# A change to a kernel

A Trainium2 kernel in raw Bass. Each change is traced through the code before it is run; then its result is given, and at the end why.

## The inputs

The reference program's inputs, by name, type and shape:

~~~text
x: float32 [8, 256, 256]
ctx_1024: float32 [8, 256, 256]
mask_BxSxS2_ff1: float32 [8, 256, 256]
mask_BxS2_ff1: float32 [8, 256]
L0_xattn_W_k: float32 [256, 256]
L0_xattn_b_k: float32 [256]
L0_xattn_W_o: float32 [256, 256]
L0_xattn_b_o: float32 [256]
L0_ffn_ln_scale: float32 [256]
L0_ffn_ln_bias: float32 [256]
L0_ffn_gate_w: float32 [8, 256]
L0_ffn_Wg: float32 [8, 256, 512]
L0_ffn_Wu: float32 [8, 256, 512]
L0_ffn_Wd: float32 [8, 512, 256]
L0_ffn_sWg: float32 [256, 512]
L0_ffn_sWu: float32 [256, 512]
L0_ffn_sWd: float32 [512, 256]
~~~

## The kernel

This version passes the check below. Parts that the changes do not touch are left out, as marked.

~~~python
from contextlib import ExitStack
import concourse.bass as bass
from concourse import mybir
from concourse.alu_op_type import AluOpType as ALU
ACT = mybir.ActivationFunctionType
AX = mybir.AxisListType
F32 = mybir.dt.float32
F16 = mybir.dt.float16
BF16 = mybir.dt.bfloat16
I32 = mybir.dt.int32
U32 = mybir.dt.uint32
P = 128
B, S, D = 8, 256, 256
QT = S // P
DC = D // P
T = B * QT
N = B * S
E, TOP_K = 8, 2
I = 512
IC = I // P
CH = D * I // P
ET = N * TOP_K // P + E - 1
ROW = D + 2
LN_EPS = 1e-5
EPS = 1e-5
TINY = 2.0 ** -64
MASKED = -1e30
SX, SW, SG, SH = 2.0 ** 8, 2.0 ** 6, 2.0 ** 8, 4.0
CHUNKS_A = 8
FIRST_CHUNKS = 3
def at_least(eng, sem, count):
    if not (isinstance(count, int) and count <= 0):
        eng.wait_ge(sem, count)
def alone(eng, passed):
    eng.sem_inc(passed, 1)
def xattn_moe_kernel(nc, x, ctx_kd, ctx_dk, cell_mask, seq_mask, wk_t, wo_t, b_o, cols, experts, dispatch, out):
    with ExitStack() as stack:
        def sb(name, shape, dt=F32):
            return stack.enter_context(nc.sbuf_tensor(name, shape, dt))
        def sem(name):
            return stack.enter_context(nc.semaphore(name))
        bank = [stack.enter_context(nc.psum_tensor(f"bank{i}", [P, 512], F32)) for i in range(8)]
        w_hi = sb("w_hi", [P, 3 * (E + 1) * CH], F16)
        w_lo = sb("w_lo", [P, 3 * (E + 1) * CH], F16)
        stage = [sb(f"stage{i}", [P, CH]) for i in range(2)]
        wk = sb("wk", [P, DC, D])
        wo = sb("wo", [P, DC, D])
        bo = sb("bo", [P, D])
        col = sb("col", [P, DC, 3 + E])
# ... lines 50 to 55 left out
        before = sb("before", [P, P], BF16)
# ... lines 57 to 60 left out
        rows = sb("rows", [P, T, ROW])
        xt_hi = sb("xt_hi", [P, T, DC, P], F16)
        xt_lo = sb("xt_lo", [P, T, DC, P], F16)
        mv3 = sb("mv3", [P, T, 2])
        work = sb("work", [P, 15 * 512])
        slot = [work[:, i * 512:(i + 1) * 512] for i in range(15)]
        def two(ap):
            return ap.rearrange("p (t d) -> p t d", t=2)
        x_in = [two(slot[0]), two(slot[1])]
# ... lines 70 to 77 left out
        pad_row = rows[:, T - 1, :]
# ... lines 79 to 92 left out
        h_hi = slot[6].bitcast(F16)[:, 0:I]
        h_lo = slot[6].bitcast(F16)[:, I:2 * I]
        xe_hi = [slot[7].bitcast(F16)[:, i * D:(i + 1) * D].rearrange("p (c t) -> p c t", c=DC) for i in range(2)]
        xe_lo = [slot[7].bitcast(F16)[:, (2 + i) * D:(3 + i) * D].rearrange("p (c t) -> p c t", c=DC) for i in range(2)]
        y = [slot[8 + i // 2][:, (i % 2) * D:(i % 2 + 1) * D] for i in range(4)]
        tok = sb("tok", [P, 4], U32)
        def et(i):
            return slot[10 + i // 4][:, (i % 4) * P:(i % 4 + 1) * P].rearrange("p (e t) -> p e t", e=E)
        def by_tile(ap):
            return ap.rearrange("p e t -> p t e")
        logit, eq, one1, one2, tmp, expo, cols_incl, offs, zero_first = [et(i) for i in range(9)]
# ... lines 104 to 106 left out
        sg_c = sb("sg_c", [P, 2, E])
# ... lines 108 to 111 left out
        te_cmp = slot[13][0:1, 0:ET * E].rearrange("p (i e) -> p i e", e=E)
        te_f = slot[13][0:1, 320:320 + 2 * ET].rearrange("p (a i) -> p a i", a=2)
        te = sb("te", [1, ET], I32)
        consts_in = sem("consts_in")
        x_loaded = [sem(f"x_loaded{i}") for i in range(2)]
        kd_loaded = [sem(f"kd_loaded{i}") for i in range(2)]
        dk_loaded = [sem(f"dk_loaded{i}") for i in range(2)]
# ... lines 119 to 122 left out
        pads_written = sem("pads_written")
# ... lines 124 to 129 left out
        gb_summed, gb_copied = sem("gb_summed"), sem("gb_copied")
# ... lines 131 to 143 left out
        xf_ready, st3_ready, mv3_ready, txf_done, xhi_ready, xlo_ready, lg_done = (
            sem("xf_ready"), sem("st3_ready"), sem("mv3_ready"), sem("txf_done"), sem("xhi_ready"),
            sem("xlo_ready"), sem("lg_done"))
        whi_ready, wlo_ready = sem("whi_ready"), sem("wlo_ready")
# ... lines 148 to 152 left out
        g_done, u_done, act_ready, h_ready, th_done, hhi_ready, hlo_ready, d_done, y_ready = (
            sem("g_done"), sem("u_done"), sem("act_ready"), sem("h_ready"), sem("th_done"), sem("hhi_ready"),
            sem("hlo_ready"), sem("d_done"), sem("y_ready"))
# ... lines 156 to 160 left out
        disp_v = dispatch.rearrange("(i p) r -> i p r", p=P)
        out_v = out.rearrange("(t p) d -> t p d", p=P)
        def ix(ap, i):
            return ap[bass.ds(i, 1)].rearrange("o p t d -> (o p) t d") if len(ap.shape) == 4 else \
                ap[bass.ds(i, 1)].rearrange("o p d -> (o p) d")
        block = stack.enter_context(nc.Block())
        @block.sync
        def _(sp):
            def load_x(b, q):
                at_least(sp, xln_ready, b - 1)
                at_least(sp, xb_ready, b - 1)
                sp.dma_start(x_in[q], ix(x_v, b)).then_inc(x_loaded[q], 16)
            def load_dk(b, q):
                at_least(sp, k_done, b - 1)
                sp.dma_start(c_dk[q], ix(dk_v, b)).then_inc(dk_loaded[q], 16)
            def load_kd(b, q):
                at_least(sp, a_done, b - 1)
                sp.dma_start(c_kd[q], ix(kd_v, b)).then_inc(kd_loaded[q], 16)
            def load_mask(b, q):
                at_least(sp, logm_ready, b - 1)
                sp.dma_start(cm[q], ix(cm_v, b)).then_inc(cm_loaded[q], 16)
            def load_seq(b):
                at_least(sp, seqm_ready, b)
                sp.dma_start(sm[:, :], seq_mask[bass.ds(b, 1), :].to_broadcast([P, S])).then_inc(sm_loaded, 16)
            def load_chunk(c, q):
                at_least(sp, wlo_ready, c - 1)
                sp.dma_start(stage[q][:, :], experts[bass.ds(c, 1)].rearrange("o p d -> (o p) d")
                             ).then_inc(w_loaded[q], 16)
            load_x(0, 0)
            sp.dma_start(wk[:, :, :], wk_t.rearrange("(c p) q -> p c q", p=P)).then_inc(consts_in, 16)
            sp.dma_start(col[:, :, :], cols).then_inc(consts_in, 16)
            sp.dma_start(bo[:, :], b_o.to_broadcast([P, D])).then_inc(consts_in, 16)
            load_dk(0, 0)
            load_mask(0, 0)
            load_seq(0)
            load_x(1, 1)
            load_kd(0, 0)
            sp.dma_start(wo[:, :, :], wo_t.rearrange("(c p) o -> p c o", p=P)).then_inc(consts_in, 16)
            load_chunk(0, 0)
            load_chunk(1, 1)
            load_dk(1, 1)
            load_mask(1, 1)
            load_kd(1, 1)
            load_chunk(2, 0)
            sp.wait_ge(consts_made, 3)
            third = ET // 3
            for i in range(3):
                sp.dma_start(disp_v[i * third:(i + 1) * third].rearrange("i p r -> p i r"),
                             pad_row.rearrange("p (o r) -> p o r", o=1).to_broadcast([P, third, ROW])
                             ).then_inc(pads_written, 16)
            sp.dma_start(out_v[T], rows[:, T - 1, 0:D]).then_inc(pads_written, 16)
            def loads(b, q):
                if not isinstance(b, int) or b + 2 < B:
                    load_x(b + 2, q)
                if not isinstance(b, int) or 1 <= b < B - 1:
                    load_dk(b + 1, 1 - q)
                    load_mask(b + 1, 1 - q)
                load_chunk(b + FIRST_CHUNKS, 1 - q)
                if not isinstance(b, int) or b + 1 < B:
                    load_seq(b + 1)
                if not isinstance(b, int) or 1 <= b < B - 1:
                    load_kd(b + 1, 1 - q)
            loads(0, 0)
            loads(1, 1)
            with sp.Fori(0, (B - 2 - 2) // 2) as turn:
                b = sp.snap(turn * 2 + 2)
                loads(b, 0)
                loads(b + 1, 1)
            loads(B - 2, 0)
            loads(B - 1, 1)
            def store_shared(s, q):
                sp.wait_ge(y_ready, s + 1)
                sp.dma_start(ix(out_v, s), y[q]).then_inc(shared_stored[q], 16)
            c0 = FIRST_CHUNKS + CHUNKS_A
            load_chunk(c0, c0 % 2)
# ... lines 236 to 245 left out
            def load_rows(i, q):
                at_least(sp, h_ready, i + T - 3)
                sp.dma_start(xg[q], ix(disp_v, i)).then_inc(xg_loaded[q], 16)
            store_shared(T - 3, (T - 3) % 2)
            for i in range(2):
# ... lines 251 to 264 left out
        def _(pool):
            pool.sem_inc(row_ready, 1)
            pool.memset(tiny[:, :], TINY).then_inc(consts_made, 1)
            pool.memset(pad_row, 0.0).then_inc(tri_zero, 1)
            pool.wait_ge(tri_zero, 1)
            pool.iota(rows[:, T - 1, D + 1:D + 2].bitcast(I32), pattern=[[1, 1]], base=N, channel_multiplier=1
# ... lines 271 to 275 left out
            def residual(b, q):
                pool.wait_ge(x_loaded[q], 8 * (b - q) + 16)
                pool.tensor_tensor(x1[:, bass.ds(b * QT, QT), :], x_in[q],
                                   bo[:, :].rearrange("p (o d) -> p o d", o=1).to_broadcast([P, QT, D]), ALU.add
                                   ).then_inc(xb_ready, 1)
            def keep_row(c):
                pool.wait_ge(xf_ready, c + 1)
                pool.tensor_copy(rows[:, bass.ds(c * QT, QT), 0:D], xf).then_inc(row_ready, 1)
            def masks(b, q):
                pool.wait_ge(logm_made, b + 1)
                alone(pool, pool_passed)
                pool.tensor_scalar(cm[q], cm[q], 0.0, MASKED, ALU.is_le, ALU.mult).then_inc(pen_ready, 1)
                pool.wait_ge(seqm_ready, b + 1)
                pool.wait_ge(pen_ready, b + 1)
                pool.tensor_tensor(log_m[:, :, :], log_m[:, :, :], cm[q], ALU.add).then_inc(pen_added, 1)
                pool.wait_ge(pen_added, b + 1)
                pool.tensor_tensor(log_m[:, :, :], log_m[:, :, :],
                                   sm_log[:, :].rearrange("p (o k) -> p o k", o=1).to_broadcast([P, QT, S]), ALU.add
                                   ).then_inc(logm_ready, 1)
            pool.wait_ge(consts_in, 64)
            residual(0, 0)
            pool.memset(ones, 1.0).then_inc(consts_made, 1)
            pool.memset(ones_b[:, :], 1.0).then_inc(consts_made, 1)
# ... lines 299 to 304 left out
            pool.iota(desc[:, :, :], pattern=[[-1, E], [0, T]], base=E, channel_multiplier=0,
                      allow_small_or_imprecise_dtypes=True).then_inc(consts_made, 1)
            pool.iota(tile_no[:, :, :], pattern=[[1, ET], [0, E]], base=0, channel_multiplier=0,
                      allow_small_or_imprecise_dtypes=True).then_inc(consts_made, 1)
            residual(2, 0)
            masks(1, 1)
# ... lines 311 to 321 left out
            masks(B - 1, 1)
            keep_row(B - 3)
            keep_row(B - 2)
            pool.wait_ge(pads_written, 64)
            pool.iota(rows[:, :, D + 1:D + 2].bitcast(I32), pattern=[[P, T], [1, 1]], base=0, channel_multiplier=1
                      ).then_inc(consts_made, 1)
            keep_row(B - 1)
# ... lines 329 to 331 left out
            for k in range(TOP_K):
                pool.wait_ge(w_ready, k + 1)
                for t in range(T):
                    pool.indirect_dma_start(dispatch, bass.IndirectOffsetOnAxis(pos[k][:, t:t + 1], 0),
                                            rows[:, t, :], None).then_inc(rows_sent[k], 16)
            for i in range(2):
                pool.wait_ge(shared_stored[i], 16 * T // 2)
# ... lines 339 to 349 left out
            for i in range(ET - 2, ET):
                add_rows(i, i % 4)
            pool.wait_ge(added, 16 * ET)
        @block.scalar
        def _(act):
            act.preload_act_table_set("natural_log_exp_and_others")
            def split_hi(c, q):
                act.wait_ge(w_loaded[q], 8 * (c - q) + 16)
                act.activation(w_hi[:, bass.ds(c * CH, CH)], stage[q][:, :], ACT.Copy, scale=SW
                               ).then_inc(whi_ready, 1)
            def rough_rstd(n, a, z_):
                act.wait_ge(ve_ready, n)
                act.activation(r0[:, a:z_], ve[:, a:z_], ACT.Ln).then_inc(ln_ready, 1)
                act.wait_ge(ln_ready, n)
                act.activation(r0[:, a:z_], r0[:, a:z_], ACT.Exp, scale=-0.5).then_inc(r0_ready, 1)
            def exps(c, q):
                act.wait_ge(max_ready, c + 1)
                for t in range(QT):
                    e = act.activation(p[:, t, :], p[:, t, :], ACT.Exp, bias=nmax[:, t:t + 1],
                                       accum_out=sums[q][:, t:t + 1])
                e.then_inc(p_ready, 1)
            def k_out(b):
                act.wait_ge(k_done, b + 1)
                for m in range(DC):
                    e = act.activation(k_t[:, m, :], two(bank[1][:, :])[:, m, :], ACT.Identity, bias=col[:, m, 2:3])
                e.then_inc(kt_ready, 1)
            def x_out(b):
                act.wait_ge(tx_done, b + 1)
                act.activation(x_t, two(bank[0][:, :]), ACT.Copy).then_inc(xt_ready, 1)
            def p_out(c):
                act.wait_ge(tp_done, c + 1)
                act.activation(p_t, two(bank[3][:, :]), ACT.Copy).then_inc(pt_ready, 1)
            def a_out(c):
                act.wait_ge(a_done, c + 1)
                act.activation(a_t, two(bank[4][:, :]), ACT.Copy).then_inc(at_ready, 1)
            def xf_hi(c):
                act.wait_ge(txf_done, c + 1)
                act.activation(xt_hi[:, bass.ds(c * QT, QT), :, :],
                               bank[6][:, :].rearrange("p (t c q) -> p t c q", t=QT, c=DC), ACT.Copy, scale=SX
                               ).then_inc(xhi_ready, 1)
# ... lines 390 to 395 left out
                act.activation(sm_log[:, :], sm[:, :], ACT.Ln, bias=tiny[:, :]).then_inc(logm_made, 1)
            act.wait_ge(consts_made, 3)
            rough_rstd(1, 2, 4)
            split_hi(0, 0)
            def step(b, q):
                reg = not isinstance(b, int)
                if reg or 3 <= b:
                    xf_hi(b - 3)
                if reg or b < B:
                    logs(b, q)
                if reg or 1 <= b <= B:
                    exps(b - 1, 1 - q)
                if reg or 1 <= b <= CHUNKS_A:
                    split_hi(b + FIRST_CHUNKS - 1, q)
                if reg or b < B + 2:
                    rough_rstd(b + 2, 0 if reg or b >= 2 else 2, 4 if reg or b + 1 < B else 2)
                if reg or 1 <= b <= B:
                    p_out(b - 1)
                if reg or b < B:
                    x_out(b)
                    k_out(b)
                if reg or 1 <= b <= B:
                    a_out(b - 1)
            step(0, 0)
            split_hi(1, 1)
            split_hi(2, 0)
            step(1, 1)
            step(2, 0)
            with act.Fori(0, (B - 1 - 3) // 2) as turn:
# ... lines 425 to 436 left out
            def silu(n, q):
                act.wait_ge(g_done, n + 1)
                at_least(act, h_ready, n)
                act.activation(g_act, bank[2 * q][:, :], ACT.Silu, scale=1.0 / (SX * SW)).then_inc(act_ready, 1)
            def h_out(n):
                act.wait_ge(th_done, n + 1)
                at_least(act, d_done, n)
                act.activation(h_hi, bank[4][:, :], ACT.Copy).then_inc(hhi_ready, 1)
            def xe_out(i, q):
                act.wait_ge(tg_done, i + 1)
                act.activation(xe_hi[q], bank[6][:, 0:D].rearrange("p (c t) -> p c t", c=DC), ACT.Copy, scale=SX
                               ).then_inc(ghi_ready, 1)
            def y_out(n, r):
                act.wait_ge(d_done, n + 1)
                at_least(act, added, 16 * (n - T - 3))
                act.activation(y[r], bank[5][:, 0:D], ACT.Copy, scale=1.0 / (SH * SW)
                               ).then_inc(y_ready, 1)
# ... lines 454 to 456 left out
            def shared(s, q):
                h_out(s - 1)
                silu(s, q)
                split_hi(s + c0, (c0 + q) % 2)
# ... lines 461 to 470 left out
            def expert(i, k, more=True, y_too=True):
                h_out(i + T - 1)
                if more:
                    xe_out(i + 1, (k + 1) % 2)
                silu(i + T, k % 2)
                if y_too:
                    y_out(i + T - 1, (k + 3) % 4)
# ... lines 478 to 491 left out
        def _(dve):
            def split_lo(c, q):
                dve.wait_ge(whi_ready, c + 1)
                dve.scalar_tensor_tensor(w_lo[:, bass.ds(c * CH, CH)], stage[q][:, :], SW,
                                         w_hi[:, bass.ds(c * CH, CH)], ALU.mult, ALU.subtract
                                         ).then_inc(wlo_ready, 1)
            def seq_penalty(b):
                dve.wait_ge(logm_made, b + 1)
                dve.tensor_scalar(sm[:, :], sm[:, :], 0.0, MASKED, ALU.is_le, ALU.mult).then_inc(smp_ready, 1)
                dve.wait_ge(smp_ready, b + 1)
                dve.tensor_tensor(sm_log[:, :], sm_log[:, :], sm[:, :], ALU.add).then_inc(seqm_ready, 1)
# ... lines 503 to 509 left out
            def norms(n, c, q1, b, q, meanwhile=None):
                a, z_ = (0 if c is not None else 2), (4 if b is not None else 2)
                if b is not None:
                    dve.wait_ge(x_loaded[q], 8 * (b - q) + 16)
                    alone(dve, dve_passed)
                    for t in range(QT):
                        i = dve.bn_stats(stats[:, 2 + t, :], x_in[q][:, t, :])
                if c is not None:
                    dve.wait_ge(p_ready, c + 1)
                    dve.reciprocal(rinv[:, :], sums[q1][:, :]).then_inc(rinv_ready, 1)
                    dve.wait_ge(rinv_ready, c + 1)
                    dve.wait_ge(o_done, c + 1)
                    dve.wait_ge(xb_ready, c + 1)
                    for t in range(QT):
                        i = dve.scalar_tensor_tensor(x1[:, bass.ds(c * QT + t, 1), :].rearrange("p o d -> p (o d)"),
                                                     two(bank[5][:, :])[:, t, :], rinv[:, t:t + 1],
                                                     x1[:, bass.ds(c * QT + t, 1), :].rearrange("p o d -> p (o d)"),
                                                     ALU.mult, ALU.add)
                    i.then_inc(x1_ready, 1)
                if c is not None:
                    dve.wait_ge(x1_ready, c + 1)
                    alone(dve, dve_passed)
                    for t in range(QT):
                        i = dve.bn_stats(stats[:, t, :], x1[:, bass.ds(c * QT + t, 1), :].rearrange("p o d -> p (o d)"))
                i.then_inc(stats_ready, 1)
                dve.wait_ge(stats_ready, n)
                alone(dve, dve_passed)
                for s in range(a, z_):
                    i = dve.bn_aggr(mv[:, s, :], stats[:, s, :])
                i.then_inc(mv_ready, 1)
                dve.wait_ge(mv_ready, n)
                v = ve[:, a:z_]
                dve.tensor_scalar(v, mv[:, a:z_, 1], LN_EPS, None, ALU.add).then_inc(ve_ready, 1)
                if meanwhile is not None:
                    meanwhile()
                dve.wait_ge(r0_ready, n)
                r = r0[:, a:z_]
                newton(r, v, r2[:, a:z_], rstd[:, a:z_], nt_ready, 3 * (n - 1))
                if c is not None:
                    dve.wait_ge(row_ready, c + 1)
                    for t in range(QT):
                        i = dve.tensor_scalar(xf[:, t, :],
                                              x1[:, bass.ds(c * QT + t, 1), :].rearrange("p o d -> p (o d)"),
                                              mv[:, t, 0:1], rstd[:, t:t + 1], ALU.subtract, ALU.mult)
                    i.then_inc(xf_ready, 1)
                if b is not None:
                    at_least(dve, tx_done, b)
                    for t in range(QT):
                        i = dve.tensor_scalar(xln[:, t, :], x_in[q][:, t, :], mv[:, 2 + t, 0:1],
                                              rstd[:, 2 + t:3 + t], ALU.subtract, ALU.mult)
                    i.then_inc(xln_ready, 1)
# ... lines 561 to 567 left out
            def xf_stats(c):
                dve.wait_ge(xf_ready, c + 1)
                alone(dve, dve_passed)
                for t in range(QT):
                    i = dve.bn_stats(stats3[:, t, :], xf[:, t, :])
                i.then_inc(st3_ready, 1)
                dve.wait_ge(st3_ready, c + 1)
                alone(dve, dve_passed)
                for t in range(QT):
                    i = dve.bn_aggr(mv_xf[:, t, :], stats3[:, t, :])
                i.then_inc(mvx_ready, 1)
                dve.wait_ge(mvx_ready, c + 1)
                dve.tensor_copy(mv3[:, bass.ds(c * QT, QT), :], mv_xf[:, :, :]).then_inc(mv3_ready, 1)
            def xf_lo(c):
                dve.wait_ge(xhi_ready, c + 1)
                dve.scalar_tensor_tensor(xt_lo[:, bass.ds(c * QT, QT), :, :].rearrange("p t c q -> p (t c q)"),
                                         bank[6][:, :], SX,
                                         xt_hi[:, bass.ds(c * QT, QT), :, :].rearrange("p t c q -> p (t c q)"),
                                         ALU.mult, ALU.subtract).then_inc(xlo_ready, 1)
            norms(1, None, None, 0, 0)
            dve.wait_ge(consts_in, 64)
            for c in range(DC):
                dve.tensor_scalar(gate_bias[:, c, 0:E], col[:, c, 3:3 + E], col[:, c, 0:1], None, ALU.mult)
                i = dve.tensor_scalar(gate_bias[:, c, E:2 * E], col[:, c, 3:3 + E], col[:, c, 1:2], None, ALU.mult)
            i.then_inc(gates_made, 1)
            dve.wait_ge(gates_made, 1)
            dve.tensor_scalar(gate_hi[:, :, :], gate_bias[:, :, 0:E], SG, None, ALU.mult).then_inc(gates_made, 1)
            dve.wait_ge(gates_made, 2)
            dve.scalar_tensor_tensor(gate_lo[:, :, :], gate_bias[:, :, 0:E], SG, gate_hi[:, :, :],
                                     ALU.mult, ALU.subtract).then_inc(gates_made, 1)
            dve.wait_ge(gb_summed, 1)
            dve.tensor_copy(sg_c[:, :, :], bank[7][:, P:P + 2 * E].rearrange("p (a e) -> p a e", a=2)
                            ).then_inc(gb_copied, 1)
            split_lo(0, 0)
            def step(b, q):
                reg = not isinstance(b, int)
                if reg or 1 <= b <= B:
                    add_mask_and_max(b - 1)
                if reg or 3 <= b:
                    xf_lo(b - 3)
                if reg or b < B + 2:
                    def meanwhile():
                        if reg or b < B:
                            seq_penalty(b)
                    norms(b + 2, b - 2 if reg or b >= 2 else None, q, b + 1 if reg or b + 1 < B else None, 1 - q,
                          meanwhile)
                if reg or 2 <= b < B + 2:
                    xf_stats(b - 2)
                if reg or 1 <= b <= CHUNKS_A:
                    split_lo(b + FIRST_CHUNKS - 1, q)
            step(0, 0)
            split_lo(1, 1)
            split_lo(2, 0)
            step(1, 1)
            step(2, 0)
            with dve.Fori(0, (B - 1 - 3) // 2) as turn:
                b = dve.snap(turn * 2 + 3)
                step(b, 1)
# ... lines 626 to 629 left out
            def then(i):
                i.then_inc(route, 1)
                count[0] += 1
                dve.wait_ge(route, count[0])
            def over_experts(ap):
                return ap.rearrange("p (o t) -> p o t", o=1).to_broadcast([P, E, T])
            def over_tiles(ap):
                return ap.rearrange("p (e o) -> p e o", o=1).to_broadcast([P, E, T])
            dve.wait_ge(mv3_ready, B)
            dve.tensor_scalar(ve3, mv3[:, :, 1], LN_EPS, None, ALU.add).then_inc(ve3_ready, 1)
            dve.wait_ge(ve3_ready, 1)
            dve.wait_ge(r03_ready, 1)
# ... lines 642 to 708 left out
            def h_low(n):
                dve.wait_ge(hhi_ready, n + 1)
                dve.tensor_tensor(h_lo, bank[4][:, :], h_hi, ALU.subtract).then_inc(hlo_ready, 1)
            def xe_low(i, q):
                dve.wait_ge(ghi_ready, i + 1)
                dve.scalar_tensor_tensor(xe_lo[q], bank[6][:, 0:D].rearrange("p (c t) -> p c t", c=DC), SX, xe_hi[q],
                                         ALU.mult, ALU.subtract).then_inc(glo_ready, 1)
# ... lines 716 to 723 left out
            def second_weights():
                dve.wait_ge(rows_sent[0], 16 * T)
                dve.tensor_scalar(rows[:, :, D], w2, SH / (SX * SW), None, ALU.mult).then_inc(w_ready, 1)
            def shared(s, q):
                h_low(s - 1)
                h_mul(s, q, shared_scale)
                y_shared(s - 1, 1 - q)
                split_lo(s + c0, (c0 + q) % 2)
# ... lines 732 to 748 left out
            split_lo(T - 1 + c0, (c0 + T - 1) % 2)
            def expert(i, k, more=True):
                h_low(i + T - 1)
                if more:
                    xe_low(i + 1, (k + 1) % 2)
                at_least(dve, added, 16 * (i - 3))
                h_mul(i + T, k % 2, xg[k][:, D:D + 1], k)
# ... lines 756 to 767 left out
        def _(pe):
            pe.wait_ge(consts_made, 3)
            def transposes(dst, src):
                for c in range(2):
                    for t in range(2):
                        i = pe.transpose(dst[:, c, t * P:(t + 1) * P], src[:, t, c * P:(c + 1) * P], ident[:, :])
                return i
            def products(dst, lhs, rhs):
                for m in range(2):
                    for c in range(2):
                        i = pe.matmul(dst[:, m, :], lhs[:, c, m * P:(m + 1) * P], rhs[:, c, :],
                                      start=(c == 0), stop=(c == 1))
                return i
            def step(b, q):
                reg = not isinstance(b, int)
                s1, s2, s3, s4 = reg or b < B, reg or 1 <= b <= B, reg or 2 <= b <= B + 1, reg or 3 <= b
                if s4:
                    pe.wait_ge(xf_ready, b - 2)
                    at_least(pe, xlo_ready, b - 3)
                    for t in range(QT):
                        for c in range(DC):
                            i = pe.transpose(bank[6][:, (t * DC + c) * P:(t * DC + c + 1) * P],
                                             xf[:, t, c * P:(c + 1) * P], ident[:, :])
                    i.then_inc(txf_done, 1)
                if s3:
                    pe.wait_ge(at_ready, b - 1)
                    at_least(pe, x1_ready, b - 2)
                    products(two(bank[5][:, :]), a_t, wo).then_inc(o_done, 1)
                if s4:
                    pe.wait_ge(xlo_ready, b - 2)
                    for t in range(QT):
                        pair = [(xt_hi, gate_hi), (xt_hi, gate_lo), (xt_lo, gate_hi)]
                        for c in range(DC):
                            for j, (a, g) in enumerate(pair):
                                i = pe.matmul(bank[7][:, bass.ds((b * QT - 3 * QT + t) * E, E)],
                                              a[:, bass.ds(b * QT - 3 * QT + t, 1), c, :].rearrange("p o q -> p (o q)"),
                                              g[:, c, :], start=(c == 0 and j == 0), stop=(c == DC - 1 and j == 2))
                    i.then_inc(lg_done, 1)
                if s1:
                    pe.wait_ge(dk_loaded[q], 8 * (b - q) + 16)
                    at_least(pe, kt_ready, b)
                    products(two(bank[1][:, :]), wk, c_dk[q]).then_inc(k_done, 1)
                if s2:
                    pe.wait_ge(p_ready, b)
                    at_least(pe, pt_ready, b - 1)
                    transposes(two(bank[3][:, :]), p).then_inc(tp_done, 1)
                if s1:
                    pe.wait_ge(xln_ready, b + 1)
                    at_least(pe, xt_ready, b)
                    transposes(two(bank[0][:, :]), xln).then_inc(tx_done, 1)
                if s2:
                    pe.wait_ge(pt_ready, b)
                    pe.wait_ge(kd_loaded[1 - q], 8 * (b - 1 - (1 - q)) + 16)
                    at_least(pe, at_ready, b - 1)
                    products(two(bank[4][:, :]), c_kd[1 - q], p_t).then_inc(a_done, 1)
                if s1:
                    pe.wait_ge(xt_ready, b + 1)
                    pe.wait_ge(kt_ready, b + 1)
                    at_least(pe, s_masked, b)
                    products(two(bank[2][:, :]), x_t, k_t).then_inc(s_done, 1)
            pe.wait_ge(consts_in, 64)
            pe.wait_ge(consts_made, 4)
            pe.wait_ge(gates_made, 3)
            for c in range(DC):
                i = pe.matmul(bank[7][:, P:P + 2 * E], ones, gate_bias[:, c, :], start=(c == 0), stop=(c == DC - 1))
            i.then_inc(gb_summed, 1)
            step(0, 0)
            step(1, 1)
            step(2, 0)
            pe.wait_ge(gb_copied, 1)
            with pe.Fori(0, (B - 1 - 3) // 2) as turn:
                b = pe.snap(turn * 2 + 3)
# ... lines 840 to 842 left out
                step(b, b % 2)
            def three(dst, pairs, last):
                n = len(pairs)
                for j, (a_hi, a_lo, off, width) in enumerate(pairs):
                    for m, (a, w) in enumerate(((a_hi, w_hi), (a_hi, w_lo), (a_lo, w_hi))):
                        i = pe.matmul(dst, a, w[:, bass.ds(off, width)] if not isinstance(off, int)
                                      else w[:, off:off + width], start=(j == 0 and m == 0), stop=(j == n - 1 and m == 2))
                i.then_inc(last, 1)
            def gate_up(n, q, xh, xl, off, between):
                at_least(pe, act_ready, n - 1)
                three(bank[2 * q][:, :], [(xh(c), xl(c), off + c * I, I) for c in range(DC)], g_done)
                between()
                at_least(pe, h_ready, n - 1)
                three(bank[2 * q + 1][:, :], [(xh(c), xl(c), off + CH + c * I, I) for c in range(DC)], u_done)
            def h_trans(n):
                pe.wait_ge(h_ready, n + 1)
                at_least(pe, hlo_ready, n)
                for j in range(IC):
                    i = pe.transpose(bank[4][:, j * P:(j + 1) * P], h[:, j * P:(j + 1) * P], ident[:, :])
                i.then_inc(th_done, 1)
            def rows_trans(i_, k):
                pe.wait_ge(xg_loaded[k], 4 * (i_ - k) + 16)
                at_least(pe, glo_ready, i_)
                for c in range(DC):
                    i = pe.transpose(bank[6][:, c * P:(c + 1) * P], xg[k][:, c * P:(c + 1) * P], ident[:, :])
                i.then_inc(tg_done, 1)
            def down(n, off):
                pe.wait_ge(hlo_ready, n + 1)
                at_least(pe, y_ready, n)
                three(bank[5][:, 0:D],
                      [(h_hi[:, j * P:(j + 1) * P], h_lo[:, j * P:(j + 1) * P], off + 2 * CH + j * D, D)
                       for j in range(IC)], d_done)
            def shared(s, q, between):
                gate_up(s, q,
                        lambda c: xt_hi[:, bass.ds(s, 1), c, :].rearrange("p o q -> p (o q)"),
                        lambda c: xt_lo[:, bass.ds(s, 1), c, :].rearrange("p o q -> p (o q)"), 0, between)
            def count_rows():
                pe.wait_ge(both_ready, 1)
                pe.wait_ge(consts_made, 6)
                flat = both[:, :, :].rearrange("p e t -> p (e t)")
                pe.matmul(bank[7][:, 2 * P:3 * P], ones_b[:, :], flat, start=True, stop=True)
                pe.matmul(bank[7][:, 3 * P:4 * P], before[:, :], flat, start=True, stop=True).then_inc(cum_done, 1)
            pe.wait_ge(wlo_ready, FIRST_CHUNKS)
            shared(0, 0, count_rows)
            for s in range(1, 3):
                shared(s, s % 2, lambda: h_trans(s - 1))
                down(s - 1, 0)
            with pe.Fori(0, (T - 1 - 3) // 2) as turn:
                s = pe.snap(turn * 2 + 3)
                for k in range(2):
                    shared(s + k, (1 + k) % 2, lambda: h_trans(s + k - 1))
                    down(s + k - 1, 0)
            def last_between():
                h_trans(T - 2)
                rows_trans(0, 0)
            shared(T - 1, 1, last_between)
            down(T - 2, 0)
            pe.wait_ge(pos_ready, 1)
            pe.wait_ge(wlo_ready, 3 * (E + 1))
            def offset(i):
                return pe.value_load(te[0:1, bass.ds(i, 1)], min_val=3 * CH, max_val=3 * E * CH)
            def expert(i, k, prev_off, more=True):
                off = offset(i)
                pe.wait_ge(glo_ready, i + 1)
                def between():
                    h_trans(i + T - 1)
                    if more:
                        rows_trans(i + 1, (k + 1) % 4)
                gate_up(i + T, k % 2, lambda c: xe_hi[k % 2][:, c, :], lambda c: xe_lo[k % 2][:, c, :], off, between)
                down(i + T - 1, prev_off)
                return off
            off = 0
            for i in range(5):
                off = expert(i, i % 4, off)
            with pe.Fori(0, (ET - 2 - 5) // 4) as turn:
                i = pe.snap(turn * 4 + 5)
                off = offset(i - 1)
                for k in range(4):
                    off = expert(i + k, (1 + k) % 4, off)
            off = expert(ET - 2, (ET - 2) % 4, offset(ET - 3))
            off = expert(ET - 1, (ET - 1) % 4, off, more=False)
            h_trans(ET + T - 1)
            down(ET + T - 1, off)
def kernel(**inputs):
    import numpy as _np
    import concourse.bacc as _bacc
    from concourse import mybir as _mybir
    from concourse.bass_utils import run_bass_kernel_spmd as _run
    f = {k: _np.ascontiguousarray(v) for k, v in inputs.items()}
    pre = "L0_ffn_"
    def packed(w, c):
        w = w.reshape(-1, c, P, w.shape[-1])
        return w.transpose(0, 2, 1, 3).reshape(w.shape[0], P, -1)
    gate, up, down = (_np.concatenate([f[pre + "s" + n][None], f[pre + n]]) for n in ("Wg", "Wu", "Wd"))
    experts = _np.stack([packed(gate, DC), packed(up, DC), packed(down, IC)], axis=1).reshape(3 * (E + 1), P, CH)
    cols = _np.concatenate([f[pre + "ln_scale"][:, None], f[pre + "ln_bias"][:, None],
                            f["L0_xattn_b_k"][:, None], f[pre + "gate_w"].T], axis=1)
    arrays = {
        "x": f["x"].reshape(N, D),
        "ctx_kd": f["ctx_1024"],
        "ctx_dk": f["ctx_1024"].transpose(0, 2, 1),
        "cell_mask": f["mask_BxSxS2_ff1"],
        "seq_mask": f["mask_BxS2_ff1"],
        "wk_t": f["L0_xattn_W_k"].T,
        "wo_t": f["L0_xattn_W_o"].T,
        "b_o": f["L0_xattn_b_o"].reshape(1, D),
        "cols": cols.reshape(DC, P, 3 + E).transpose(1, 0, 2),
        "experts": experts,
    }
    arrays = {f"in_{k}_dram": _np.ascontiguousarray(v) for k, v in arrays.items()}
    nc = _bacc.Bacc("TRN2", target_bir_lowering=False, num_devices=1)
    args = [nc.dram_tensor(k, v.shape, _mybir.dt.from_np(v.dtype), kind="ExternalInput").ap()
            for k, v in arrays.items()]
    dispatch = nc.dram_tensor("dispatch", (ET * P, ROW), _mybir.dt.float32, kind="Internal").ap()
    out = nc.dram_tensor("out_0_dram", (N + P, D), _mybir.dt.float32, kind="ExternalOutput").ap()
    xattn_moe_kernel(nc, *args, dispatch, out)
    r = _run(nc, [arrays], core_ids=[0])
    return r.results[0]["out_0_dram"][:N].reshape(B, S, D)
~~~

## The check

Each version is built for the chip and then run in the instruction-level simulator with its race detector on. The run must end, and the outputs must be finite and agree with the reference within bounds. A version can fail by a data race, a semaphore race, a deadlock, NaN or inf, wrong values, a read of memory that it has not written, or a refusal by the build. The simulator fills memory that was never written with NaN and refuses most reads of bytes that still belong to an earlier tile.

## Change 1, to the kernel above

~~~diff
--- before.py
+++ after.py
@@ -26,8 +26,9 @@
 TINY = 2.0 ** -64
 MASKED = -1e30
 SX, SW, SG, SH = 2.0 ** 8, 2.0 ** 6, 2.0 ** 8, 4.0
-CHUNKS_A = 8
-FIRST_CHUNKS = 3
+CHUNKS_A = 9
+FIRST_CHUNKS = 2
+PADS = -(-ET // B)
 def at_least(eng, sem, count):
     if not (isinstance(count, int) and count <= 0):
         eng.wait_ge(sem, count)
@@ -40,8 +41,8 @@
         def sem(name):
             return stack.enter_context(nc.semaphore(name))
         bank = [stack.enter_context(nc.psum_tensor(f"bank{i}", [P, 512], F32)) for i in range(8)]
-        w_hi = sb("w_hi", [P, 3 * (E + 1) * CH], F16)
-        w_lo = sb("w_lo", [P, 3 * (E + 1) * CH], F16)
+        w_parts = sb("w_parts", [P, 2, 3 * (E + 1) * CH], F16)
+        w_hi, w_lo = w_parts[:, 0, :], w_parts[:, 1, :]
         stage = [sb(f"stage{i}", [P, CH]) for i in range(2)]
         wk = sb("wk", [P, DC, D])
         wo = sb("wo", [P, DC, D])
@@ -112,7 +113,7 @@
         te_cmp = slot[13][0:1, 0:ET * E].rearrange("p (i e) -> p i e", e=E)
         te_f = slot[13][0:1, 320:320 + 2 * ET].rearrange("p (a i) -> p a i", a=2)
         te = sb("te", [1, ET], I32)
-        consts_in = sem("consts_in")
+        wk_in, wo_in, cols_in = sem("wk_in"), sem("wo_in"), sem("cols_in")
         x_loaded = [sem(f"x_loaded{i}") for i in range(2)]
         kd_loaded = [sem(f"kd_loaded{i}") for i in range(2)]
         dk_loaded = [sem(f"dk_loaded{i}") for i in range(2)]
@@ -187,39 +188,38 @@
                 sp.dma_start(stage[q][:, :], experts[bass.ds(c, 1)].rearrange("o p d -> (o p) d")
                              ).then_inc(w_loaded[q], 16)
             load_x(0, 0)
-            sp.dma_start(wk[:, :, :], wk_t.rearrange("(c p) q -> p c q", p=P)).then_inc(consts_in, 16)
-            sp.dma_start(col[:, :, :], cols).then_inc(consts_in, 16)
-            sp.dma_start(bo[:, :], b_o.to_broadcast([P, D])).then_inc(consts_in, 16)
             load_dk(0, 0)
+            sp.dma_start(wk[:, :, :], wk_t.rearrange("(c p) q -> p c q", p=P)).then_inc(wk_in, 16)
             load_mask(0, 0)
             load_seq(0)
+            sp.dma_start(col[:, :, :], cols).then_inc(cols_in, 16)
+            sp.dma_start(bo[:, :], b_o.to_broadcast([P, D])).then_inc(cols_in, 16)
             load_x(1, 1)
+            load_dk(1, 1)
             load_kd(0, 0)
-            sp.dma_start(wo[:, :, :], wo_t.rearrange("(c p) o -> p c o", p=P)).then_inc(consts_in, 16)
+            load_mask(1, 1)
             load_chunk(0, 0)
+            sp.dma_start(wo[:, :, :], wo_t.rearrange("(c p) o -> p c o", p=P)).then_inc(wo_in, 16)
             load_chunk(1, 1)
-            load_dk(1, 1)
-            load_mask(1, 1)
             load_kd(1, 1)
-            load_chunk(2, 0)
             sp.wait_ge(consts_made, 3)
-            third = ET // 3
-            for i in range(3):
-                sp.dma_start(disp_v[i * third:(i + 1) * third].rearrange("i p r -> p i r"),
-                             pad_row.rearrange("p (o r) -> p o r", o=1).to_broadcast([P, third, ROW])
+            sp.dma_start(out_v[T], rows[:, T - 1, 0:D]).then_inc(pads_written, 16)
+            def pad(b):
+                sp.dma_start(disp_v[bass.ds(b * PADS, PADS)].rearrange("i p r -> p i r"),
+                             pad_row.rearrange("p (o r) -> p o r", o=1).to_broadcast([P, PADS, ROW])
                              ).then_inc(pads_written, 16)
-            sp.dma_start(out_v[T], rows[:, T - 1, 0:D]).then_inc(pads_written, 16)
             def loads(b, q):
                 if not isinstance(b, int) or b + 2 < B:
                     load_x(b + 2, q)
                 if not isinstance(b, int) or 1 <= b < B - 1:
                     load_dk(b + 1, 1 - q)
                     load_mask(b + 1, 1 - q)
-                load_chunk(b + FIRST_CHUNKS, 1 - q)
+                load_chunk(b + FIRST_CHUNKS, q)
                 if not isinstance(b, int) or b + 1 < B:
                     load_seq(b + 1)
                 if not isinstance(b, int) or 1 <= b < B - 1:
                     load_kd(b + 1, 1 - q)
+                pad(b)
             loads(0, 0)
             loads(1, 1)
             with sp.Fori(0, (B - 2 - 2) // 2) as turn:
@@ -228,6 +228,7 @@
                 loads(b + 1, 1)
             loads(B - 2, 0)
             loads(B - 1, 1)
+            load_chunk(B + FIRST_CHUNKS, B % 2)
             def store_shared(s, q):
                 sp.wait_ge(y_ready, s + 1)
                 sp.dma_start(ix(out_v, s), y[q]).then_inc(shared_stored[q], 16)
@@ -292,7 +293,7 @@
                 pool.tensor_tensor(log_m[:, :, :], log_m[:, :, :],
                                    sm_log[:, :].rearrange("p (o k) -> p o k", o=1).to_broadcast([P, QT, S]), ALU.add
                                    ).then_inc(logm_ready, 1)
-            pool.wait_ge(consts_in, 64)
+            pool.wait_ge(cols_in, 32)
             residual(0, 0)
             pool.memset(ones, 1.0).then_inc(consts_made, 1)
             pool.memset(ones_b[:, :], 1.0).then_inc(consts_made, 1)
@@ -322,7 +323,7 @@
             masks(B - 1, 1)
             keep_row(B - 3)
             keep_row(B - 2)
-            pool.wait_ge(pads_written, 64)
+            pool.wait_ge(pads_written, 16 * (B + 1))
             pool.iota(rows[:, :, D + 1:D + 2].bitcast(I32), pattern=[[P, T], [1, 1]], base=0, channel_multiplier=1
                       ).then_inc(consts_made, 1)
             keep_row(B - 1)
@@ -396,7 +397,7 @@
                 act.activation(sm_log[:, :], sm[:, :], ACT.Ln, bias=tiny[:, :]).then_inc(logm_made, 1)
             act.wait_ge(consts_made, 3)
             rough_rstd(1, 2, 4)
-            split_hi(0, 0)
+            act.wait_ge(cols_in, 32)
             def step(b, q):
                 reg = not isinstance(b, int)
                 if reg or 3 <= b:
@@ -417,8 +418,8 @@
                 if reg or 1 <= b <= B:
                     a_out(b - 1)
             step(0, 0)
-            split_hi(1, 1)
-            split_hi(2, 0)
+            for c in range(FIRST_CHUNKS):
+                split_hi(c, c)
             step(1, 1)
             step(2, 0)
             with act.Fori(0, (B - 1 - 3) // 2) as turn:
@@ -585,7 +586,7 @@
                                          xt_hi[:, bass.ds(c * QT, QT), :, :].rearrange("p t c q -> p (t c q)"),
                                          ALU.mult, ALU.subtract).then_inc(xlo_ready, 1)
             norms(1, None, None, 0, 0)
-            dve.wait_ge(consts_in, 64)
+            dve.wait_ge(cols_in, 32)
             for c in range(DC):
                 dve.tensor_scalar(gate_bias[:, c, 0:E], col[:, c, 3:3 + E], col[:, c, 0:1], None, ALU.mult)
                 i = dve.tensor_scalar(gate_bias[:, c, E:2 * E], col[:, c, 3:3 + E], col[:, c, 1:2], None, ALU.mult)
@@ -595,10 +596,6 @@
             dve.wait_ge(gates_made, 2)
             dve.scalar_tensor_tensor(gate_lo[:, :, :], gate_bias[:, :, 0:E], SG, gate_hi[:, :, :],
                                      ALU.mult, ALU.subtract).then_inc(gates_made, 1)
-            dve.wait_ge(gb_summed, 1)
-            dve.tensor_copy(sg_c[:, :, :], bank[7][:, P:P + 2 * E].rearrange("p (a e) -> p a e", a=2)
-                            ).then_inc(gb_copied, 1)
-            split_lo(0, 0)
             def step(b, q):
                 reg = not isinstance(b, int)
                 if reg or 1 <= b <= B:
@@ -616,9 +613,12 @@
                 if reg or 1 <= b <= CHUNKS_A:
                     split_lo(b + FIRST_CHUNKS - 1, q)
             step(0, 0)
-            split_lo(1, 1)
-            split_lo(2, 0)
+            for c in range(FIRST_CHUNKS):
+                split_lo(c, c)
             step(1, 1)
+            dve.wait_ge(gb_summed, 1)
+            dve.tensor_copy(sg_c[:, :, :], bank[7][:, P:P + 2 * E].rearrange("p (a e) -> p a e", a=2)
+                            ).then_inc(gb_copied, 1)
             step(2, 0)
             with dve.Fori(0, (B - 1 - 3) // 2) as turn:
                 b = dve.snap(turn * 2 + 3)
@@ -783,7 +783,6 @@
                 s1, s2, s3, s4 = reg or b < B, reg or 1 <= b <= B, reg or 2 <= b <= B + 1, reg or 3 <= b
                 if s4:
                     pe.wait_ge(xf_ready, b - 2)
-                    at_least(pe, xlo_ready, b - 3)
                     for t in range(QT):
                         for c in range(DC):
                             i = pe.transpose(bank[6][:, (t * DC + c) * P:(t * DC + c + 1) * P],
@@ -825,14 +824,15 @@
                     pe.wait_ge(kt_ready, b + 1)
                     at_least(pe, s_masked, b)
                     products(two(bank[2][:, :]), x_t, k_t).then_inc(s_done, 1)
-            pe.wait_ge(consts_in, 64)
+            pe.wait_ge(wk_in, 16)
+            step(0, 0)
             pe.wait_ge(consts_made, 4)
             pe.wait_ge(gates_made, 3)
             for c in range(DC):
                 i = pe.matmul(bank[7][:, P:P + 2 * E], ones, gate_bias[:, c, :], start=(c == 0), stop=(c == DC - 1))
             i.then_inc(gb_summed, 1)
-            step(0, 0)
             step(1, 1)
+            pe.wait_ge(wo_in, 16)
             step(2, 0)
             pe.wait_ge(gb_copied, 1)
             with pe.Fori(0, (B - 1 - 3) // 2) as turn:
@@ -843,17 +843,17 @@
                 step(b, b % 2)
             def three(dst, pairs, last):
                 n = len(pairs)
-                for j, (a_hi, a_lo, off, width) in enumerate(pairs):
-                    for m, (a, w) in enumerate(((a_hi, w_hi), (a_hi, w_lo), (a_lo, w_hi))):
-                        i = pe.matmul(dst, a, w[:, bass.ds(off, width)] if not isinstance(off, int)
-                                      else w[:, off:off + width], start=(j == 0 and m == 0), stop=(j == n - 1 and m == 2))
+                for j, (a_hi, a_lo, w) in enumerate(pairs):
+                    for m, (a, part) in enumerate(((a_hi, 0), (a_hi, 1), (a_lo, 0))):
+                        i = pe.matmul(dst, a, w[:, part, :], start=(j == 0 and m == 0), stop=(j == n - 1 and m == 2))
                 i.then_inc(last, 1)
-            def gate_up(n, q, xh, xl, off, between):
+            def gate_up(n, q, xh, xl, w, between):
                 at_least(pe, act_ready, n - 1)
-                three(bank[2 * q][:, :], [(xh(c), xl(c), off + c * I, I) for c in range(DC)], g_done)
+                three(bank[2 * q][:, :], [(xh(c), xl(c), w[:, :, c * I:(c + 1) * I]) for c in range(DC)], g_done)
                 between()
                 at_least(pe, h_ready, n - 1)
-                three(bank[2 * q + 1][:, :], [(xh(c), xl(c), off + CH + c * I, I) for c in range(DC)], u_done)
+                three(bank[2 * q + 1][:, :],
+                      [(xh(c), xl(c), w[:, :, CH + c * I:CH + (c + 1) * I]) for c in range(DC)], u_done)
             def h_trans(n):
                 pe.wait_ge(h_ready, n + 1)
                 at_least(pe, hlo_ready, n)
@@ -866,63 +866,67 @@
                 for c in range(DC):
                     i = pe.transpose(bank[6][:, c * P:(c + 1) * P], xg[k][:, c * P:(c + 1) * P], ident[:, :])
                 i.then_inc(tg_done, 1)
-            def down(n, off):
+            def down(n, w):
                 pe.wait_ge(hlo_ready, n + 1)
                 at_least(pe, y_ready, n)
                 three(bank[5][:, 0:D],
-                      [(h_hi[:, j * P:(j + 1) * P], h_lo[:, j * P:(j + 1) * P], off + 2 * CH + j * D, D)
+                      [(h_hi[:, j * P:(j + 1) * P], h_lo[:, j * P:(j + 1) * P],
+                        w[:, :, 2 * CH + j * D:2 * CH + (j + 1) * D])
                        for j in range(IC)], d_done)
+            w_shared = w_parts[:, :, 0:3 * CH]
             def shared(s, q, between):
                 gate_up(s, q,
                         lambda c: xt_hi[:, bass.ds(s, 1), c, :].rearrange("p o q -> p (o q)"),
-                        lambda c: xt_lo[:, bass.ds(s, 1), c, :].rearrange("p o q -> p (o q)"), 0, between)
+                        lambda c: xt_lo[:, bass.ds(s, 1), c, :].rearrange("p o q -> p (o q)"), w_shared, between)
             def count_rows():
                 pe.wait_ge(both_ready, 1)
                 pe.wait_ge(consts_made, 6)
                 flat = both[:, :, :].rearrange("p e t -> p (e t)")
                 pe.matmul(bank[7][:, 2 * P:3 * P], ones_b[:, :], flat, start=True, stop=True)
                 pe.matmul(bank[7][:, 3 * P:4 * P], before[:, :], flat, start=True, stop=True).then_inc(cum_done, 1)
-            pe.wait_ge(wlo_ready, FIRST_CHUNKS)
+            pe.wait_ge(wlo_ready, 3)
             shared(0, 0, count_rows)
             for s in range(1, 3):
                 shared(s, s % 2, lambda: h_trans(s - 1))
-                down(s - 1, 0)
+                down(s - 1, w_shared)
             with pe.Fori(0, (T - 1 - 3) // 2) as turn:
                 s = pe.snap(turn * 2 + 3)
                 for k in range(2):
                     shared(s + k, (1 + k) % 2, lambda: h_trans(s + k - 1))
-                    down(s + k - 1, 0)
+                    down(s + k - 1, w_shared)
             def last_between():
                 h_trans(T - 2)
                 rows_trans(0, 0)
             shared(T - 1, 1, last_between)
-            down(T - 2, 0)
+            down(T - 2, w_shared)
             pe.wait_ge(pos_ready, 1)
             pe.wait_ge(wlo_ready, 3 * (E + 1))
-            def offset(i):
-                return pe.value_load(te[0:1, bass.ds(i, 1)], min_val=3 * CH, max_val=3 * E * CH)
-            def expert(i, k, prev_off, more=True):
-                off = offset(i)
+            def weights(i):
+                off = pe.value_load(te[0:1, bass.ds(i, 1)], min_val=3 * CH, max_val=3 * E * CH)
+                return w_parts[:, :, bass.ds(off, 3 * CH)]
+            def expert(i, k, w, w_before, more=True):
                 pe.wait_ge(glo_ready, i + 1)
                 def between():
                     h_trans(i + T - 1)
                     if more:
                         rows_trans(i + 1, (k + 1) % 4)
-                gate_up(i + T, k % 2, lambda c: xe_hi[k % 2][:, c, :], lambda c: xe_lo[k % 2][:, c, :], off, between)
-                down(i + T - 1, prev_off)
-                return off
-            off = 0
-            for i in range(5):
-                off = expert(i, i % 4, off)
+                gate_up(i + T, k % 2, lambda c: xe_hi[k % 2][:, c, :], lambda c: xe_lo[k % 2][:, c, :], w, between)
+                w_last = w_before()
+                w_next = weights(i + 1) if more else None
+                down(i + T - 1, w_last)
+                return w_next
+            def experts_from(i, first, count, w, w_before, ends=False):
+                for k in range(count):
+                    w_next = expert(i + k, (first + k) % 4, w, w_before, more=not (ends and k == count - 1))
+                    w_before, w = (lambda w=w: w), w_next
+                return w_before
+            experts_from(0, 0, 5, weights(0), lambda: w_shared)
             with pe.Fori(0, (ET - 2 - 5) // 4) as turn:
                 i = pe.snap(turn * 4 + 5)
-                off = offset(i - 1)
-                for k in range(4):
-                    off = expert(i + k, (1 + k) % 4, off)
-            off = expert(ET - 2, (ET - 2) % 4, offset(ET - 3))
-            off = expert(ET - 1, (ET - 1) % 4, off, more=False)
+                experts_from(i, 1, 4, weights(i), lambda: weights(i - 1))
+            w_before = experts_from(ET - 2, (ET - 2) % 4, 2, weights(ET - 2), lambda: weights(ET - 3), ends=True)
             h_trans(ET + T - 1)
-            down(ET + T - 1, off)
+            down(ET + T - 1, w_before())
 def kernel(**inputs):
     import numpy as _np
     import concourse.bacc as _bacc
@@ -953,7 +957,7 @@
     nc = _bacc.Bacc("TRN2", target_bir_lowering=False, num_devices=1)
     args = [nc.dram_tensor(k, v.shape, _mybir.dt.from_np(v.dtype), kind="ExternalInput").ap()
             for k, v in arrays.items()]
-    dispatch = nc.dram_tensor("dispatch", (ET * P, ROW), _mybir.dt.float32, kind="Internal").ap()
+    dispatch = nc.dram_tensor("dispatch", (B * PADS * P, ROW), _mybir.dt.float32, kind="Internal").ap()
     out = nc.dram_tensor("out_0_dram", (N + P, D), _mybir.dt.float32, kind="ExternalOutput").ap()
     xattn_moe_kernel(nc, *args, dispatch, out)
     r = _run(nc, [arrays], core_ids=[0])
~~~

### Trace

1. The diff, in order:
 - `CHUNKS_A` 8 to 9, `FIRST_CHUNKS` 3 to 2, new `PADS`.
 - `w_hi`, `w_lo` become views of `w_parts`.
 - `consts_in` splits into `wk_in`, `wo_in`, `cols_in`.
 - SP: first loads reordered, chunk 2 no longer preloaded, pads written by `pad(b)` per turn, `load_chunk(b + FIRST_CHUNKS, q)` instead of `1 - q`, and a new `load_chunk(B + FIRST_CHUNKS, B % 2)`. These touch `stage`, `w_loaded`, `pads_written` and `disp_v`.
 - Pool: waits `cols_in` 32 and `pads_written` 16 * 9.
 - ACT and DVE: the first splits move; the `gb_summed` wait and `sg_c` copy move after `step(1, 1)`.
 - PE: one `xlo_ready` wait removed, `step(0, 0)` moved before the gate bias matmul, waits on `wk_in` and `wo_in`, weight slices passed as access patterns, `value_load` moved.
 - `dispatch` grows to `B * PADS * P` rows.

2. Constants. T = 16, ET = 32 + 7 = 39, PADS = 5, so `pad(0..7)` covers tiles 0 to 39 of a 40-tile `dispatch`: in bounds. `pads_written` gets 1 + 8 DMAs, 16 * 9 = 144, and the Pool waits for 144. `pad_row` and the index column of tile T-1 are rewritten only by the iota and `keep_row(B - 1)` after that wait. `keep_row(B - 2)` touches tiles 12 and 13 only. Closed.

3. Could the wait for 144 close a cycle? `loads(7)` needs `load_chunk(9, 1)`, hence `wlo_ready` >= 8, reached at DVE step 6. DVE step 9 (c = 7) needs `row_ready` 8, which is the initial one plus `keep_row(0..6)`, all before the Pool's wait. No cycle on these lines.

4. Constants' readers. `bo` and `col` are covered by `cols_in` 32 on Pool, DVE and ACT (before `k_out`). `wk` is covered by `wk_in` 16 before PE `step(0, 0)`. `wo` is first read in s3 at b = 2, after `wo_in` 16. `ident` is covered by `consts_made` 3 at the head of the PE block, as before.

5. Removed `at_least(pe, xlo_ready, b - 3)`. Does the bank 6 transpose overwrite data still being read? At step b-1 the PE already executed `pe.wait_ge(xlo_ready, b - 3)` before its gate matmuls, and `xf_lo` itself waits `xhi_ready`. Both readers of the old bank 6 are behind that wait. Redundant.

6. `gb_summed` moved. PE: step 0, gate bias matmul, step 1, step 2, wait `gb_copied`. DVE: gates, step 0, splits, step 1, copy, step 2. The PE matmul needs only `gates_made` 3, which precedes DVE step 0. PE steps 1 and 2 do not use bank 7 (s4 begins at b = 3). No cycle, no bank 7 overlap.

7. Stage parity, as loaded. `load_chunk(0, 0)`, `load_chunk(1, 1)`, then `loads(b, q)` gives chunk b + 2 in stage q = b % 2: chunk 2 in stage 0, chunk 3 in stage 1, chunk 9 in stage 1. Then chunk 10 in stage 0 and chunk c0 = 11 in stage 1. So chunk c sits in stage c % 2.

8. Stage parity, as read. ACT step still has `split_hi(b + FIRST_CHUNKS - 1, q)` and DVE `split_lo(b + FIRST_CHUNKS - 1, q)`; no hunk alters either. With FIRST_CHUNKS = 3, step 1 read chunk 3 from stage 1. Now step 1 is `split_hi(2, 1)`: chunk 2's slot of `w_hi`, from stage 1, while chunk 2 lies in stage 0. The parity is reversed.

9. Counts at step 1. `act.wait_ge(w_loaded[q], 8 * (c - q) + 16)` is 8 * (2 - 1) + 16 = 24 on `w_loaded[1]`. Chunk 1 brings 16 and chunk 3 brings 32. Chunk 3 is issued by `loads(1, 1)` once `wlo_ready` >= 2, which `split_lo(1, 1)` provides. So 24 is met while chunk 3 arrives. By the Trainium skill's DMA page, an intermediate value does not tell which bytes have landed; only the full 16 does. The read of `stage[1]` is therefore not ordered after all of chunk 3's write.

10. Does it hang instead? Step 2: `split_hi(3, 0)` waits 8 * 3 + 16 = 40 on `w_loaded[0]`; chunks 0, 2, 4 give 48, and chunk 4 needs `wlo_ready` 3, reached in step 1. Step 5: `split_hi(6, 1)` waits 56; chunks 1, 3, 5, 7 give 64. Step 8: `split_hi(9, 0)` waits 88; chunk 10 brings 96 and needs `wlo_ready` 9, reached at step 7. Step 9: `split_hi(10, 1)` waits 88; chunk 11 brings 96 and needs `wlo_ready` 10, reached at step 8. No deadlock from these counts.

11. Writes into `stage[0]`. Chunk 2's DMA is issued after `wlo_ready` >= 1. Chunk 4's DMA to the same bytes is issued after `wlo_ready` >= 3. The third split waited only on `w_loaded[1]` >= 24. Nothing before chunk 4's issue waits for `w_loaded[0]` to reach 32. Both are on SP, but the Trainium skill's DMA page says two DMAs through one engine or queue are not ordered. This is a write-write pair that `w_loaded[0]` does not order. Later reuse, such as chunk 6 over 4, is behind the wait for 40, which needs the later increment.

12. Values. Slot 2 of the weights receives chunk 3, slot 3 chunk 4, up to slot 10 receiving chunk 11. Slot 2 is the shared down projection and slots 3 to 10 belong to experts, so even with harmless timing the outputs are wrong.

13. Remaining PE code. `weights(i)` spans at most 24 CH + 3 CH = 27 CH, the size of a part. `w[:, part, :]` is one contiguous F16 run per partition of width 512 or 256, legal as a moving operand. `experts_from(0, 0, 5, ...)` pairs each `down` with the previous expert. In the loop, `weights(i - 1)` supplies the first `down`; the last `down` uses expert 38. `shared(0, ...)` waits `wlo_ready` 3, covering slots 0 to 2. The weights storage total is unchanged. These close.

14. Weighing. The parity fault is certain. It shows first as an unordered access to `stage`: the half-count read of `stage[1]` at step 1. It comes long before the outputs are compared. Wrong values would follow if the detector accepted that order. The forecast is a data race, with wrong values as the main alternative.

Verdict before the run: it fails with a data race (chance of passing: 3 in 100).

### Result

The version failed with a semaphore race.

~~~text
SemaphoreRace: Activation (I-683) waits for semaphore $113 w_loaded1 >= 24, which can be met part-way through SP (I-85) (incremented it to 32): on hardware the wait may pass before all of it has landed.
~~~

## Trying a fix

Steps 8 and 9 found this fault. The wait for 24 on `w_loaded1` is `split_hi(2, 1)`, while the increment to 32 at I-85 is chunk 3's load; `split_lo` shares the reversed parity. Both need stage `1 - q`, matching the new loads.

~~~diff
--- before.py
+++ after.py
@@ -408,5 +408,5 @@
                     exps(b - 1, 1 - q)
                 if reg or 1 <= b <= CHUNKS_A:
-                    split_hi(b + FIRST_CHUNKS - 1, q)
+                    split_hi(b + FIRST_CHUNKS - 1, 1 - q)
                 if reg or b < B + 2:
                     rough_rstd(b + 2, 0 if reg or b >= 2 else 2, 4 if reg or b + 1 < B else 2)
@@ -612,5 +612,5 @@
                     xf_stats(b - 2)
                 if reg or 1 <= b <= CHUNKS_A:
-                    split_lo(b + FIRST_CHUNKS - 1, q)
+                    split_lo(b + FIRST_CHUNKS - 1, 1 - q)
             step(0, 0)
             for c in range(FIRST_CHUNKS):
~~~

Step b now splits chunk b + 1 from stage (b + 1) % 2, so chunk 2 waits for 32 on `w_loaded[0]` and chunk 3 for 32 on `w_loaded[1]`, both full counts. Chunk b + 1 needs `wlo_ready` b, reached at step b - 2, so no cycle appears. Chunks 10 and 11 keep the alternation. The remaining risk is a second fault in the moved waits, the padding or the dynamic weight slices, which this message hid; a pass is likely. Chance of passing: 84 in 100.

The patched version passed the check.

The pass confirms that the two hunks together cure the fault on the simulator; the version was not run on a chip, and neither hunk was tested alone. They add no wait and give up no part of the change. The forecast's "reached at step b - 2" fails at b = 1 and b = 2: chunk 2 needs `wlo_ready` 1 and chunk 3 needs `wlo_ready` 2, which `split_lo(0, 0)` and `split_lo(1, 1)` give between steps 0 and 1. Its "Chunks 10 and 11 keep the alternation" rests partly on left-out lines: on ACT and DVE the call of `step` for b = 9 and the split of chunk 11 are not printed.

## Why change 1 failed

The Trainium skill's DMA page gives the rule: only the full increment of 16 shows that a DMA's data has landed. Before the change `load_chunk(b + FIRST_CHUNKS, 1 - q)` matched the split's `q`: `split_hi(3, 1)` waited for 32, exactly chunks 1 and 3. A chip could read stale or half-landed bytes, and even on kind timing slot 2 would get the wrong chunk (not run).

The trace in hindsight. Steps 8 and 9 reached the cause with the right numbers. Step 14 went wrong in naming it: it forecast a data race on `stage`. It did not weigh that the wait itself is at fault, before the read that follows it: a wait that can be met by part of a DMA's increment is reported as a semaphore race.

Step 11 ends with a false close. It says chunk 6 over chunk 4 is safe "behind the wait for 40". On `w_loaded[0]` the totals are 32 after chunk 2 and 48 after chunk 4, so 40 is again half-way and does not show that chunk 4 has landed; step 9's own rule forbids that close.

Two other steps say "only" where the code has more, without bearing on the failure. Step 2 says that only the iota and `keep_row(B - 1)` rewrite `pad_row`; `second_weights` also rewrites its column D, but it waits for `rows_sent[0]`, which the Pool's sends after the `pads_written` wait provide. Step 6 says that the gate bias matmul needs only `gates_made` 3; the PE also waits for `consts_made` 4 before it. The patched version keeps these lines and passed.

Its other finding, that `w_loaded[0]` does not order chunk 4's DMA after chunk 2's in `stage[0]`, holds but was not reported. The patched version lacks it: the third split waits for 32 on `w_loaded[0]` before `wlo_ready` reaches 3, which chunk 4's load needs.

To carry over. When a change shifts which buffer of a pair a DMA fills, recompute for every consumer both the buffer index and the wait count. A count that a DMA can meet part-way through its 16 steps is a semaphore race at the wait, before any race on the data.
